# A change to a kernel

A Trainium2 kernel in raw Bass. Each change is traced through the code before it is run; then its result is given, and at the end why.

## The inputs

From the reference program:

~~~python
kernel_name = 'mk_gnn_preln_d4_gnn_r8_3bf275'
~~~

The reference program's inputs, by name, type and shape:

~~~text
x: float32 [6250, 64]
src: int32 [200000]
dst: int32 [200000]
edge_type_8: int32 [200000]
edge_weight: float32 [200000]
L0_gnn_w1: float32 [64, 64]
L0_gnn_b1: float32 [64]
L0_gnn_w2: float32 [64, 64]
L0_gnn_b2: float32 [64]
L1_gnn_W1: float32 [128, 64]
L1_gnn_b1: float32 [64]
L1_gnn_W2: float32 [64, 64]
L1_gnn_b2: float32 [64]
L2_gnn_W_self: float32 [64, 64]
L2_gnn_b_self: float32 [64]
L2_gnn_W_neigh: float32 [64, 64]
L2_gnn_b_neigh: float32 [64]
L3_gnn_basis1: float32 [4, 64, 64]
L3_gnn_comp1: float32 [8, 4]
L3_gnn_root1: float32 [64, 64]
L3_gnn_bias1: float32 [64]
L3_gnn_basis2: float32 [4, 64, 64]
L3_gnn_comp2: float32 [8, 4]
L3_gnn_root2: float32 [64, 64]
L3_gnn_bias2: float32 [64]
~~~

## The kernel

This version passes the check below. Parts that the changes do not touch are left out, as marked.

~~~python
import concourse.bass as bass
from concourse import mybir
from contextlib import ExitStack
N = 6250
E = 200000
D = 64
T = 8
NB = 4
P = 128
J = 50
NPAD = P * J
G = 4
# ... lines 13 to 18 left out
AW = D + T
JG = 10
NG = J // JG
# ... lines 22 to 24 left out
EPS = 1e-5
ROUND = 1.5 * 2.0 ** 23
def gnn_kernel(nc, x, src, dst, typ, wgt, dst_row, prev_row, typ_row,
# ... lines 28 to 34 left out
    AX = mybir.AxisListType
    tab = nc.dram_tensor("node_table", [NPAD, D], f32).ap()
# ... lines 37 to 41 left out
    with ExitStack() as ctx:
        def sb(name, shape, dt=f32):
            return ctx.enter_context(nc.sbuf_tensor(name, shape, dt))
        def sem(name):
            return ctx.enter_context(nc.semaphore(name))
# ... lines 47 to 52 left out
        xs = sb("xs", [P, J, D])
        hs = sb("hs", [P, J, D])
        ws = sb("ws", [P, J, D])
        es = sb("es", [P, J, D])
        rs = sb("rs", [P, J, D])
        ax = sb("ax", [P, J, AW])
        cnt = sb("cnt", [P, J, T])
        odeg = sb("odeg", [P, J])
        deg = sb("deg", [P, J])
        dmask = sb("dmask", [P, J])
        gcnf = sb("gcnf", [P, J])
        meanf = sb("meanf", [P, J])
        csum = sb("csum", [P, J])
        pre = sb("pre", [P, 1])
        st = [sb(f"st{n}", [P, J]) for n in range(3)]
# ... lines 68 to 71 left out
        dst_e, fa = part(es, 0), part(es, 1)
        fb, typ_e = part(rs, 0), part(rs, 1)
        row_d, row_p = part(ax, 0), part(ax, 1)
# ... lines 75 to 82 left out
        bd = {n: sb(f"bd_{n}", [P, P]) for n in ("g1", "g2", "ea", "eb", "sf", "ng", "r1", "r2")}
        bias = {n: sb(f"bias_{n}", [P, D]) for n in ("g1", "g2", "ea", "sf", "ng", "r1", "r2")}
        ew2 = sb("ew2", [D, D])
        eb2 = sb("eb2", [D, 1])
        wz = [sb(f"wz{n}", [P, 2, T * D]) for n in range(2)]
# ... lines 88 to 100 left out
        tsl = sb("tsl", [P, 2, JG * D])
        cuts = [K * G * AW, 2 * SC, 2 * SC, 2 * SC, 2 * SC]
        shared = sb("shared", [P, max(sum(cuts), 2 * 5 * T * D)])
        at = [sum(cuts[:n]) for n in range(len(cuts))]
# ... lines 105 to 107 left out
        ysl = shared[:, 0:2 * 5 * T * D].rearrange("p (b j n) -> p b j n", b=2, j=5)
# ... lines 109 to 113 left out
        def bank(n, w=512):
            return ps[:, 512 * n:512 * n + w]
        def wide(n):
            return ps[:, 1024 * n:1024 * n + JG * D]
        s_edge = sem("edges_loaded")
        s_x = sem("x_loaded")
# ... lines 120 to 133 left out
        s_tabrdy = sem("table_values_ready")
        s_tab = sem("table_written")
        s_tot = sem("partition_totals_ready")
        s_pre = sem("partition_prefix_summed")
# ... lines 138 to 144 stand in the diff
        s_turn = sem("rows_transposed")
        s_scan = sem("superchunks_scanned")
        s_back = sem("scans_transposed_back")
        s_evac = sem("scan_rows_evacuated")
# ... lines 149 to 159 left out
        s_lin = sem("node_features_ready")
        s_lt = sem("node_groups_transposed")
        s_lc = sem("node_transposes_copied")
# ... lines 163 to 173 stand in the diff
        s_go_pe = sem("products_begun")
        s_fin = sem("result_ready")
        s_out = sem("result_written")
        MLP = 1
        NPASS = 5
        idx_tab = [src_i, src_i, src_i, srct_i, srct_i]
# ... lines 180 to 189 stand in the diff
        def steps(eng, count, per, body, lag=0):
            for i in range(PEEL):
                for k in range(per):
# ... lines 193 to 203 left out
        n_w = 2 * len(bd) + len(bias) + 2 + 6 + 1
        block = ctx.enter_context(nc.Block())
        @block.sync
        def _(sp):
            sp.dma_start(src_i[:, 0:NCH], src).then_inc(s_edge, 16)
            sp.dma_start(xs[:, :, :], x.rearrange("(p j) d -> p j d", j=J)).then_inc(s_x, 16)
            sp.dma_start(row_d.bitcast(i32), dst_row).then_inc(s_row, 16)
            sp.dma_start(row_p.bitcast(i32), prev_row).then_inc(s_row, 16)
            sp.dma_start(row_t.bitcast(i32), typ_row).then_inc(s_row, 16)
            sp.dma_start(dst_e.bitcast(i32), dst).then_inc(s_row, 16)
            sp.dma_start(typ_e.bitcast(i32), typ).then_inc(s_row, 16)
            sp.wait_ge(s_flag, 1)
            pad = K * SC // P
            for row_dram, row in ((keep_d, keep_r), (typ_d, typ_r)):
                sp.dma_start(row_dram[0:EP].rearrange("(p m) -> p m", p=P), row).then_inc(s_rowd, 16)
                sp.dma_start(row_dram[EP:EP + K * SC].rearrange("(p m) -> p m", p=P), row[:, 0:pad]
                             ).then_inc(s_rowd, 16)
            sp.wait_ge(s_zs, 1)
            for n, (w, b) in {"g1": (gcn_w1, gcn_b1), "g2": (gcn_w2, gcn_b2),
                              "ea": (edge_w1[0:D, :], edge_b1), "eb": (edge_w1[D:2 * D, :], None),
                              "sf": (self_wT, self_b), "ng": (neigh_wT, neigh_b),
                              "r1": (root1, bias1), "r2": (root2, bias2)}.items():
                sp.dma_start(bd[n][0:D, 0:D], w).then_inc(s_w, 16)
                sp.dma_start(bd[n][D:P, D:P], w).then_inc(s_w, 16)
                if b is not None:
                    sp.dma_start(bias[n][:, :], b[None, :].to_broadcast([P, D])).then_inc(s_w, 16)
            sp.dma_start(ew2[:, :], edge_w2).then_inc(s_w, 16)
            sp.dma_start(eb2[:, :], edge_b2[:, None]).then_inc(s_w, 16)
            for n, (ba, co) in enumerate(((basis1, comp1), (basis2, comp2))):
                for h in range(2):
                    sp.dma_start(bas[n][D * h:D * h + D, :, :], ba.rearrange("b i o -> i b o")).then_inc(s_w, 16)
# ... lines 235 to 249 stand in the diff
                             ).then_inc(s_keep[k], 16)
                if q == MLP:
                    sp.dma_start(axe[:, k, :, :],
                                 spread[bass.ds(s * SC, SC), :].rearrange("(p g) d -> p g d", g=G)
                                 ).then_inc(s_axe[k], 16)
                    sp.dma_start(typb[D:AW, k, :], typ_d[bass.ds(s * SC, SC)][None, :].to_broadcast([T, SC])
                                 ).then_inc(s_axe[k], 16)
            def edge_pass(q):
                if q == MLP:
                    sp.wait_ge(s_scat, 16 * J)
                for k in range(K):
                    since(sp, s_keep[k], 16 * KEEPF * q)
                    loads(q, k, k)
                def step(s, i, k, live):
                    sp.wait_ge(s_evac, q * NS + s + 1)
                    sp.dma_start(scans[bass.ds(s * SC, SC), :].rearrange("(p g) d -> p g d", g=G),
# ... lines 266 to 289 stand in the diff
            for b in bd.values():
                nc.gpsimd.memset(b[:, :], 0.0)
            for w in wz:
# ... lines 293 to 303 left out
            nc.gpsimd.memset(lower[:, :], 0.0).then_inc(s_const, 1)
            pool.wait_ge(s_const, 1)
            nc.gpsimd.affine_select(out=ident[:, :], in_=ident[:, :], compare_op=ALU.not_equal, fill=1.0,
# ... lines 307 to 316 stand in the diff
                def step(s, i, k, live):
                    pool.wait_ge(s_idx, q * IDXF + s + 1)
                    since(pool, s_turn, q * NS + s - (K - 1))
                    pool.sem_inc(s_go_pool, 1)
                    for g in range(G):
                        nc.gpsimd.indirect_dma_start(gat[:, k, g, :], None, table[:, :],
                                                     bass.IndirectOffsetOnAxis(ap=idx[:, k, g:g + 1], axis=0)
# ... lines 324 to 326 left out
                    pool.wait_ge(s_dump[k], 16 * NI * (q + 1))
                if q == 0:
                    pool.wait_ge(s_endi, 1)
# ... lines 330 to 340 stand in the diff
                edge_pass(q)
        @block.scalar
        def _(act):
            act.wait_ge(s_zs, 1)
            for z in range(zero_parts):
# ... lines 346 to 369 stand in the diff
                    if q == MLP and live(0):
                        act.wait_ge(s_hsum, s + 1)
                        nc.scalar.activation(hsm[0:D, k % 2, :], hsm[0:D, k % 2, :], ACT.Relu).then_inc(s_relu, 1)
                    if q == MLP and live(1):
                        b = (k - 1) % 2
                        act.wait_ge(s_mlp, s)
                        since(act, s_scan, q * NS + s - 2)
                        nc.scalar.activation(zed[0:D, b, :], bank(6)[0:D, :], ACT.Relu,
                                             bias=eb2[:, 0:1]).then_inc(s_zed, 1)
                        act.wait_ge(s_wsum, s)
                        nc.scalar.copy(inv_s[:, bass.ds((s - 1) * G, G)], bank(7, G)).then_inc(s_wev, 1)
                    if live(lag):
                        i1, k1 = lagged(i, k, lag)
                        act.wait_ge(s_back, q * NS + s - lag + 1)
                        since(act, s_dump[k1], 16 * (q * NI + i1))
# ... lines 385 to 457 stand in the diff
                link(v.tensor_scalar(q, q, ROUND, None, ALU.subtract))
                link(v.scalar_tensor_tensor(out=r, in0=q, scalar=-float(J), in1=f, op0=ALU.mult, op1=ALU.add))
# ... lines 460 to 465 stand in the diff
            link(v.tensor_copy(hi_s[:, :], fb))
            v.scalar_tensor_tensor(out=srct_i[:, 0:NCH], in0=fa, scalar=float(T), in1=typ_e.bitcast(i32),
                                   op0=ALU.mult, op1=ALU.add)
            link(v.memset(odeg[:, :], 0.0))
            dve.wait_ge(s_const, 2)
            def count_sources(s, i, k, live):
                if live(0):
                    b = k % 2
                    since(dve, s_hist, s - 1)
                    for rows_, ids, vals, w in ((oh[:, b, :, :], iota_hi, hi_s, P), (ol[:, b, :, :], iota_lo, lo_s, J)):
                        last = v.tensor_tensor(rows_, ids[:, :, :],
                                               vals[:, bass.ds(s * HB, HB)].unsqueeze(1).to_broadcast([P, w, HB]),
                                               ALU.is_equal)
                    last.then_inc(s_oh, 1)
                if live(1):
                    dve.wait_ge(s_hist, s)
                    since(dve, s_histr, s - 1)
# ... lines 483 to 492 stand in the diff
            link(v.tensor_copy(fa, dst_e.bitcast(i32)))
            split(fa, fb, fa)
            v.tensor_copy(hi_s[:, :], fb)
            link(v.scalar_tensor_tensor(out=lo_s[:, :], in0=fa, scalar=float(T), in1=typ_e.bitcast(i32),
                                        op0=ALU.mult, op1=ALU.add))
# ... lines 498 to 500 left out
            link(v.tensor_tensor(bd["ea"][:, :], bd["ea"][:, :], bd["eb"][:, :], ALU.subtract))
            for n in range(2):
                for b in range(NB):
                    last = v.tensor_tensor(wprod[:, :, b, :], bas[n][:, b, :].unsqueeze(1).to_broadcast([P, T, D]),
                                           com[n][:, :, b:b + 1].to_broadcast([P, T, D]), ALU.mult)
                link(last)
                for h in range(2):
                    half = slice(D * h, D * h + D)
                    last = v.tensor_reduce(out=wz[n][half, h, :].rearrange("p (t o) -> p t o", t=T),
                                           in_=wprod[half, :, :, :].rearrange("p t b o -> p t o b"),
                                           axis=AX.X, op=ALU.add)
                link(last)
            def edge_pass(q):
# ... lines 514 to 517 left out
                def step(s, i, k, live):
                    b = k % 2
                    if live(0):
                        dve.wait_ge(s_gat[k], 16 * G * (q * NI + i + 1))
                        v.tensor_copy(idx[:, k, :], idx_tab[q][:, bass.ds((s + K) * G, G)]).then_inc(s_idx, 1)
                        if scale is not None:
                            v.tensor_tensor(gat[:, k, :, :], gat[:, k, :, :],
                                            scale[:, bass.ds(s * G, G)].unsqueeze(2).to_broadcast([P, G, D]),
                                            ALU.mult).then_inc(s_scl, 1)
                    if q == 0 and live(0):
                        since(dve, s_cc, s - 1)
                        v.tensor_tensor(oh[:, b, :, 0:G], iota_hi[:, :, 0:G],
                                        hi_s[:, bass.ds(s * G, G)].unsqueeze(1).to_broadcast([P, P, G]),
                                        ALU.is_equal)
                        v.tensor_tensor(olt[:, b, :, :], iota_lt[:, :, :],
                                        lo_s[:, bass.ds(s * G, G)].unsqueeze(1).to_broadcast([P, J * T, G]),
                                        ALU.is_equal).then_inc(s_coh, 1)
                    if q == MLP and live(0):
                        dve.wait_ge(s_turn, q * NS + s + 1)
                        dve.wait_ge(s_keep[k], 16 * (q * KEEPF + i + 1))
                        since(dve, s_fil, s)
                        v.tensor_tensor_scan(fil[0:AW, b, :], keep[:, k, :], bank(4 + b)[0:AW, :],
                                             fil[0:AW, 1 - b, SC - 1:SC], ALU.mult, ALU.add).then_inc(s_fil, 1)
                        dve.wait_ge(s_fil, s + 1)
                        since(dve, s_mlp, s - 1)
                        v.tensor_tensor(hsm[0:D, b, :], bank(b)[0:D, :], fil[0:D, b, :], ALU.add).then_inc(s_hsum, 1)
                        dve.wait_ge(s_axe[k], 32 * (i + 1))
                        since(dve, s_wsum, s - 1)
                        v.scalar_tensor_tensor(out=tpr[D:AW, b, :], in0=typb[D:AW, k, :], scalar=typc[D:AW, 0:1],
                                               in1=fil[D:AW, b, :], op0=ALU.is_equal, op1=ALU.mult
                                               ).then_inc(s_tpr, 1)
                    if q == 0 and live(1):
                        dve.wait_ge(s_cc, s)
                        since(dve, s_ccr, s - 1)
                        c = cnt[:, :, :].rearrange("p j t -> p (j t)")
                        v.tensor_tensor(c, c, bank(4 + (1 - b), J * T), ALU.add).then_inc(s_ccr, 1)
                    if live(1):
# ... lines 555 to 558 left out
                        else:
                            dve.wait_ge(s_turn, q * NS + s)
                            dve.wait_ge(s_keep[k1], 16 * (q * KEEPF + i1 + 1))
                            values, op = bank(1 - b)[0:D, :], ALU.add
                        since(dve, s_scan, q * NS + s - 1)
                        since(dve, s_back, q * NS + s - 2)
# ... lines 565 to 572 stand in the diff
            v.tensor_tensor_scan(csum[:, :], ones[:, :], deg[:, :], 0.0, ALU.mult, ALU.add).then_inc(s_tot, 1)
            link(v.tensor_scalar(dmask[:, :], deg[:, :], 1.0, None, ALU.min))
            dve.wait_ge(s_pre, 1)
            link(v.tensor_copy(pre[:, :], bank(6, 1)))
            link(v.tensor_scalar(csum[:, :], csum[:, :], pre[:, 0:1], None, ALU.add))
            v.tensor_scalar(end_i[:, :], csum[:, :], -1.0, 0.0, ALU.add, ALU.max).then_inc(s_endi, 1)
            link(v.tensor_tensor(st[2][:, :], csum[:, :], deg[:, :], ALU.subtract))
# ... lines 580 to 640 stand in the diff
            def count_sources(s, i, k, live):
                b = k % 2
                pe.wait_ge(s_oh, s + 1)
                since(pe, s_histr, s - 1)
                for c in range(HB):
                    last = nc.tensor.matmul(bank(b, J), oh[:, b, :, c], ol[:, b, :, c],
# ... lines 647 to 690 stand in the diff
                scaled = sum(w is not None for w in wgt_tab[:q])
                def by_edge(a, g):
                    return a.rearrange("d (p g) -> d g p", g=G)[:, g, :]
                def step(s, i, k, live):
                    b = k % 2
                    if live(0):
# ... lines 697 to 700 left out
                        if mlp:
                            since(pe, s_hsum, s - 1)
                        else:
                            since(pe, s_scan, q * NS + s - 1)
                        pe.sem_inc(s_go_pe, 1)
                        for g in range(G):
                            last = nc.tensor.transpose(by_edge(bank(b)[0:D, :], g), gat[:, k, g, :], ident[:, :])
                        if mlp:
                            pe.wait_ge(s_axe[k], 32 * (i + 1))
                            since(pe, s_tpr, s - 1)
                            pe.sem_inc(s_go_pe, 1)
                            for g in range(G):
                                last = nc.tensor.transpose(by_edge(bank(4 + b)[0:AW, :], g), axe[:, k, g, :],
                                                           ident[:, :])
                        last.then_inc(s_turn, 1)
                    if q == 0 and live(0):
                        pe.wait_ge(s_coh, s + 1)
                        since(pe, s_ccr, s - 1)
                        for g in range(G):
                            last = nc.tensor.matmul(bank(4 + b, J * T), oh[:, b, :, g], olt[:, b, :, g],
                                                    start=(g == 0), stop=(g == G - 1))
                        last.then_inc(s_cc, 1)
                    if mlp and live(1):
                        pe.wait_ge(s_relu, s)
                        since(pe, s_zed, s - 1)
                        pe.sem_inc(s_go_pe, 1)
                        nc.tensor.matmul(bank(6)[0:D, :], ew2[:, :], hsm[0:D, 1 - b, :],
                                         start=True, stop=True).then_inc(s_mlp, 1)
                        pe.wait_ge(s_tpr, s)
                        since(pe, s_wev, s - 1)
                        for g in range(G):
                            last = nc.tensor.matmul(bank(7)[:, g:g + 1], by_edge(tpr[D:AW, 1 - b, :], g),
                                                    ones[D:AW, 0:1], start=True, stop=True)
                        last.then_inc(s_wsum, 1)
                    if live(lag):
                        b1 = (k - lag) % 2
                        pe.wait_ge(s_scan, q * NS + s - lag + 1)
                        since(pe, s_evac, q * NS + s - lag - 1)
                        pe.sem_inc(s_go_pe, 1)
                        for g in range(G):
                            last = nc.tensor.transpose(bank(2 + b1)[:, g * D:g * D + D],
                                                       by_edge(scn[:, b1, :], g), ident[0:D, 0:D])
                        last.then_inc(s_back, 1)
                steps(pe, NI, K, step, lag)
# ... lines 745 to 771 stand in the diff
    import concourse.bacc as _bacc
    from concourse import mybir as _mybir
    from concourse.bass_utils import run_bass_kernel_spmd as _run
# ... lines 775 to 782 left out
    before = _np.concatenate([_np.full(1, -1, dst.dtype), dst[:-1]])
    x = _np.concatenate([a["x"], _np.zeros((NPAD - N, D), a["x"].dtype)])
    data = [
        ("x", x), ("src", by_superchunk(src)), ("dst", by_superchunk(dst)), ("typ", by_superchunk(typ)),
        ("wgt", by_superchunk(pad(a["edge_weight"], 0))),
        ("dst_row", dst.reshape(P, NCH)), ("prev_row", before.reshape(P, NCH)), ("typ_row", typ.reshape(P, NCH)),
# ... lines 789 to 797 left out
    for name, value in data:
        arrays[f"in_{name}"] = _np.ascontiguousarray(value)
        args.append(nc.dram_tensor(f"in_{name}", value.shape, _mybir.dt.from_np(value.dtype), kind="ExternalInput").ap())
    out = nc.dram_tensor("out_0", (N, D), _mybir.dt.float32, kind="ExternalOutput").ap()
# ... lines 802 to 804 left out
~~~

## The check

Each version is built for the chip and then run in the instruction-level simulator with its race detector on. The run must end, and the outputs must be finite and agree with the reference within bounds. A version can fail by a data race, a semaphore race, a deadlock, NaN or inf, wrong values, a read of memory that it has not written, or a refusal by the build. The simulator fills memory that was never written with NaN and refuses most reads of bytes that still belong to an earlier tile.

## Change 1, to the kernel above

~~~diff
--- before.py
+++ after.py
@@ -138,7 +138,7 @@
         s_endi = sem("end_index_ready")
         s_sprd = sem("spread_rows_ready")
         s_scat = sem("spread_rows_scattered")
-        s_ends = sem("end_rows_gathered")
+        s_ends = [sem(f"end_rows_gathered{g}") for g in range(NG)]
         s_idx = sem("index_slots_filled")
         s_gat = [sem(f"rows_gathered{k}") for k in range(K)]
         s_scl = sem("rows_scaled")
@@ -163,11 +163,12 @@
         s_lm = sem("node_groups_multiplied")
         s_le = sem("node_products_read")
         s_ym = sem("typed_columns_multiplied")
-        s_yv = sem("typed_columns_read_by_vector")
-        s_ya = sem("typed_columns_read_by_scalar")
+        s_ya = sem("typed_columns_read")
         s_yd = [sem(f"typed_rows_written{k}") for k in range(2)]
         s_sq = sem("sqrt_input_ready")
         s_rt = sem("sqrt_done")
+        s_mean = sem("means_of_x_ready")
+        s_cen = sem("x_centred_and_squared")
         s_gi = sem("gelu_input_ready")
         s_go = sem("gelu_done")
         s_go_pool = sem("gathers_begun")
@@ -180,10 +181,39 @@
         wgt_tab = [None, None, wgt_s, inv_s, inv_s]
         IDXF = NS + K
         KEEPF = NI + 1
-        LIN = ["g1", "g2", "ea", "eb", "sf", "ng", "y0", "r1", "y1", "r2"]
-        HY = J // 2
-        def plain_before(n):
-            return sum(not m.startswith("y") for m in LIN[:n])
+        ORDER_T, ORDER_M = [], []
+        for t in range(NG + 2):
+            for name, g in (("g2", t - 1), ("ab", t - 2), ("g1", t)):
+                if 0 <= g < NG:
+                    ORDER_T.append((name, g))
+                    ORDER_M += [("ea", g), ("eb", g)] if name == "ab" else [(name, g)]
+        ORDER_T += [("sf", g) for g in range(NG)]
+        ORDER_M += [("sf", g) for g in range(NG)]
+        for t in range(NG + 1):
+            if t > 0:
+                ORDER_T.append(("y0", t - 1))
+            if t < NG:
+                ORDER_T.append(("ng", t))
+                ORDER_M.append(("ng", t))
+            if t > 0:
+                ORDER_M.append(("y0", t - 1))
+        for name in ("r1", "y1", "r2"):
+            ORDER_T += [(name, g) for g in range(NG)]
+            ORDER_M += [(name, g) for g in range(NG)]
+        BY_VECTOR = [key for key in ORDER_T if key[0] != "g2"]
+        PLAIN = [key for key in ORDER_M if key[0] not in ("y0", "y1")]
+        def product_slot(key):
+            return 3 if key[0] in ("ng", "r1", "r2") else 2 + PLAIN.index(key) % 2
+        def slot_read(key):
+            before = [n for n, other in enumerate(PLAIN[:PLAIN.index(key)]) if product_slot(other) == product_slot(key)]
+            return before[-1] + 1 if before else 0
+        def features_used(c):
+            if c < 2:
+                return 0
+            name, g = ORDER_T[c - 2]
+            return ORDER_M.index(("eb" if name == "ab" else name, g)) + 1
+        def plain_until(name):
+            return max(n for n, key in enumerate(PLAIN) if key[0] == name) + 1
         def since(eng, semaphore, value):
             if not isinstance(value, int) or value > 0:
                 eng.wait_ge(semaphore, value)
@@ -235,15 +265,16 @@
                 sp.dma_start(com[n][:, :, :], co[None, :, :].to_broadcast([P, T, NB])).then_inc(s_w, 16)
             sp.dma_start(wgt_s[:, :], wgt).then_inc(s_w, 16)
             sp.wait_ge(s_rowd, 64)
-            def table(q, rows):
-                sp.wait_ge(s_tabrdy, q + 1)
-                sp.dma_start(tab.rearrange("(p j) d -> p j d", j=J), rows[:, :, :]).then_inc(s_tab, 16)
+            def table(q, rows, parts):
+                for g in range(parts):
+                    c = slice(g * J // parts, (g + 1) * J // parts)
+                    sp.wait_ge(s_tabrdy, 1 + (q - 1) * NG + g + 1 if q else 1)
+                    sp.dma_start(tab.rearrange("(p j) d -> p j d", j=J)[:, c, :], rows[:, c, :]).then_inc(s_tab, 16)
             def typed_table(m):
                 rows = ytab.rearrange("(p j t) d -> p j (t d)", j=J, t=T)
                 for y in range(J // 5):
                     c = 5 * y + 5
-                    sp.wait_ge(s_yv, m * HY + (c + 1) // 2)
-                    sp.wait_ge(s_ya, m * HY + c // 2)
+                    sp.wait_ge(s_ya, m * J + c)
                     sp.dma_start(rows[:, 5 * y:c, :], ysl[:, y % 2, :, :]).then_inc(s_yd[y % 2], 16)
             def loads(q, s, k):
                 sp.dma_start(keep[:, k, :], keep_d[bass.ds(s * SC, SC)][None, :].to_broadcast([AW, SC])
@@ -266,24 +297,26 @@
                                  dmp[:, k, :, :]).then_inc(s_dump[k], 16)
                     loads(q, s + K, k)
                 steps(sp, NI, K, step)
-            table(0, ws)
+            table(0, ws, 1)
             edge_pass(0)
-            table(1, ws)
+            table(1, ws, NG)
             edge_pass(1)
             for k in range(K):
                 sp.wait_ge(s_axe[k], 32 * KEEPF)
-            table(2, hs)
+            table(2, hs, NG)
             edge_pass(2)
             typed_table(0)
             edge_pass(3)
             typed_table(1)
             edge_pass(4)
-            sp.wait_ge(s_fin, 1)
-            sp.dma_start(out.rearrange("(p j) d -> p j d", j=J), ws[0:N // J, :, :]).then_inc(s_out, 16)
+            for g in range(NG):
+                c = slice(g * JG, g * JG + JG)
+                sp.wait_ge(s_fin, g + 1)
+                sp.dma_start(out.rearrange("(p j) d -> p j d", j=J)[:, c, :], ws[0:N // J, c, :]).then_inc(s_out, 16)
             for k in range(K):
                 sp.wait_ge(s_dump[k], 16 * NI * NPASS)
                 sp.wait_ge(s_keep[k], 16 * KEEPF * NPASS)
-            sp.wait_ge(s_out, 16)
+            sp.wait_ge(s_out, 16 * NG)
         @block.gpsimd
         def _(pool):
             nc.gpsimd.memset(zero[:, :], 0.0)
@@ -307,10 +340,15 @@
                                     base=0, pattern=[[-1, P]], channel_multiplier=1)
             nc.gpsimd.affine_select(out=lower[:, :], in_=lower[:, :], compare_op=ALU.is_ge, fill=1.0,
                                     base=0, pattern=[[-1, P]], channel_multiplier=1).then_inc(s_const, 1)
+            pool.wait_ge(s_mean, 1)
+            nc.gpsimd.tensor_tensor(hs[:, :, :], xs[:, :, :], st[2][:, :].unsqueeze(2).to_broadcast([P, J, D]),
+                                    ALU.subtract).then_inc(s_cen, 1)
+            pool.wait_ge(s_cen, 1)
+            nc.gpsimd.tensor_tensor(ws[:, :, :], hs[:, :, :], hs[:, :, :], ALU.mult).then_inc(s_cen, 1)
             def edge_pass(q):
                 table = tab if q < 3 else ytab
                 if q < 3:
-                    pool.wait_ge(s_tab, 16 * (q + 1))
+                    pool.wait_ge(s_tab, 16 * (1 + q * NG))
                 else:
                     for y in range(2):
                         pool.wait_ge(s_yd[y], 16 * NG * (q - 2))
@@ -330,11 +368,12 @@
                 for j in range(J):
                     nc.gpsimd.indirect_dma_start(es[:, j, :], None, scans[:, :],
                                                  bass.IndirectOffsetOnAxis(ap=end_i[:, j:j + 1], axis=0)
-                                                 ).then_inc(s_ends, 16)
+                                                 ).then_inc(s_ends[j // JG], 16)
             edge_pass(0)
-            pool.wait_ge(s_sprd, 1)
             pool.wait_ge(s_zero, 16 * zero_parts)
             for j in range(J):
+                if j % JG == 0:
+                    pool.wait_ge(s_sprd, j // JG + 1)
                 nc.gpsimd.indirect_dma_start(spread[:, :], bass.IndirectOffsetOnAxis(ap=start_i[:, j:j + 1], axis=0),
                                              ax[:, j, :], None).then_inc(s_scat, 16)
             for q in range(1, NPASS):
@@ -346,24 +385,24 @@
                 r = min(zero_per, zero_rows - z * zero_per)
                 act.dma_start(spread[z * zero_per:z * zero_per + r, :].rearrange("(p r) d -> p (r d)", p=P),
                               zero[:, 0:r // P * AW]).then_inc(s_zero, 16)
-            def root(n):
-                act.wait_ge(s_sq, n + 1)
-                nc.scalar.activation(st[1][:, :], st[0][:, :], ACT.Sqrt).then_inc(s_rt, 1)
-            def keep_transposed(c):
+            roots = [0]
+            def root(c=slice(0, J)):
+                roots[0] += 1
+                act.wait_ge(s_sq, roots[0])
+                nc.scalar.activation(st[1][:, c], st[0][:, c], ACT.Sqrt).then_inc(s_rt, 1)
+            def keep_transposed(name, g):
+                c = ORDER_T.index((name, g))
                 act.wait_ge(s_lt, c + 1)
-                since(act, s_lm, c - 1)
+                since(act, s_lm, features_used(c))
                 nc.scalar.copy(tsl[:, c % 2, :], wide(c % 2)).then_inc(s_lc, 1)
-            def product(n):
-                for g in range(NG):
-                    keep_transposed(n * NG + g)
-            def typed(n, m):
-                for g in range(NG):
-                    keep_transposed(n * NG + g)
-                    for j in range(g * JG + 1, g * JG + JG, 2):
-                        act.wait_ge(s_ym, m * J + j + 1)
-                        y = j // 5
-                        since(act, s_yd[y % 2], 16 * (m * NG + y // 2))
-                        nc.scalar.copy(ysl[:, y % 2, j % 5, :], bank(4 + j % 4)).then_inc(s_ya, 1)
+            def typed(m, g):
+                for j in range(g * JG, g * JG + JG):
+                    act.wait_ge(s_ym, m * J + j + 1)
+                    y = j // 5
+                    since(act, s_yd[y % 2], 16 * (m * NG + y // 2))
+                    nc.scalar.copy(ysl[:, y % 2, j % 5, :], bank(4 + j % 2)).then_inc(s_ya, 1)
+            def group(g):
+                return slice(g * JG, g * JG + JG)
             def edge_pass(q):
                 lag = 2 if q == MLP else 1
                 def step(s, i, k, live):
@@ -385,73 +424,87 @@
                         nc.scalar.copy(dmp[:, k1, :, :].rearrange("p g d -> p (g d)"),
                                        bank(2 + k1 % 2, G * D)).then_inc(s_evac, 1)
                 steps(act, NI, K, step, lag)
-            root(0)
-            root(1)
+            root()
+            root()
             act.wait_ge(s_w, 16 * n_w)
             edge_pass(0)
-            root(2)
-            product(0)
-            act.wait_ge(s_gi, 1)
-            nc.scalar.activation(hs[:, :, :], hs[:, :, :], ACT.Gelu).then_inc(s_go, 1)
-            product(1)
-            root(3)
-            product(2)
-            product(3)
+            root()
+            for t in range(NG + 2):
+                if 0 <= t - 1 < NG:
+                    keep_transposed("g2", t - 1)
+                if 0 <= t - 2 < NG:
+                    keep_transposed("ab", t - 2)
+                if 0 <= t - 1 < NG:
+                    root(group(t - 1))
+                if t < NG:
+                    keep_transposed("g1", t)
+                    act.wait_ge(s_gi, t + 1)
+                    nc.scalar.activation(hs[:, group(t), :], hs[:, group(t), :], ACT.Gelu).then_inc(s_go, 1)
             edge_pass(1)
-            root(4)
-            product(4)
+            for g in range(NG):
+                root(group(g))
+            for g in range(NG):
+                keep_transposed("sf", g)
             edge_pass(2)
-            product(5)
-            root(5)
-            typed(6, 0)
-            product(7)
+            for t in range(NG + 1):
+                if t > 0:
+                    keep_transposed("y0", t - 1)
+                if t < NG:
+                    keep_transposed("ng", t)
+                    root(group(t))
+                if t > 0:
+                    typed(0, t - 1)
+            for g in range(NG):
+                keep_transposed("r1", g)
             edge_pass(3)
-            typed(8, 1)
-            product(9)
+            for g in range(NG):
+                keep_transposed("y1", g)
+                typed(1, g)
+            for g in range(NG):
+                keep_transposed("r2", g)
             edge_pass(4)
             act.wait_ge(s_zero, 16 * zero_parts)
         @block.vector
         def _(dve):
             v = nc.vector
-            chained, roots, lins = [0], [0], [0]
+            chained, roots = [0], [0]
             def link(ins):
                 chained[0] += 1
                 ins.then_inc(s_v, 1)
                 dve.wait_ge(s_v, chained[0])
-            def rsqrt(result, made):
+            def root_input(made):
                 made.then_inc(s_sq, 1)
+            def rsqrt(result, c=slice(0, J)):
                 roots[0] += 1
                 dve.wait_ge(s_rt, roots[0])
-                link(v.reciprocal(result, st[1][:, :]))
-            def cols(a, w=D):
-                return a.unsqueeze(2).to_broadcast([P, J, w])
+                link(v.reciprocal(result, st[1][:, c]))
+            def cols(a, w=J):
+                return a.unsqueeze(2).to_broadcast([P, w, D])
             def rows(a, n=J):
                 return a[:, :].unsqueeze(1).to_broadcast([P, n, D])
-            def layernorm(last):
-                link(v.tensor_reduce(out=st[0][:, :], in_=xs[:, :, :], axis=AX.X, op=ALU.add))
-                link(v.tensor_scalar(st[2][:, :], st[0][:, :], 1.0 / D, None, ALU.mult))
-                link(v.tensor_tensor(hs[:, :, :], xs[:, :, :], cols(st[2][:, :]), ALU.subtract))
-                link(v.tensor_tensor(ws[:, :, :], hs[:, :, :], hs[:, :, :], ALU.mult))
-                link(v.tensor_reduce(out=st[0][:, :], in_=ws[:, :, :], axis=AX.X, op=ALU.add))
-                rsqrt(st[2][:, :], v.tensor_scalar(st[0][:, :], st[0][:, :], 1.0 / D, EPS, ALU.mult, ALU.add))
-                last(v.scalar_tensor_tensor(out=hs[:, :, :], in0=hs[:, :, :], scalar=0.0,
-                                            in1=cols(st[2][:, :]), op0=ALU.max, op1=ALU.mult))
-            def features(ins):
-                ins.then_inc(s_lin, 1)
-            def product(n, write, first=None):
+            def group(g):
+                return slice(g * JG, g * JG + JG)
+            def centre(c):
+                link(v.tensor_reduce(out=st[0][:, c], in_=xs[:, c, :], axis=AX.X, op=ALU.add))
+                link(v.tensor_scalar(st[2][:, c], st[0][:, c], 1.0 / D, None, ALU.mult))
+                link(v.tensor_tensor(hs[:, c, :], xs[:, c, :], cols(st[2][:, c], JG), ALU.subtract))
+                link(v.tensor_tensor(ws[:, c, :], hs[:, c, :], hs[:, c, :], ALU.mult))
+                link(v.tensor_reduce(out=st[0][:, c], in_=ws[:, c, :], axis=AX.X, op=ALU.add))
+                root_input(v.tensor_scalar(st[0][:, c], st[0][:, c], 1.0 / D, EPS, ALU.mult, ALU.add))
+            def norm(c):
+                rsqrt(st[2][:, c], c)
+                return v.scalar_tensor_tensor(out=hs[:, c, :], in0=hs[:, c, :], scalar=0.0,
+                                              in1=cols(st[2][:, c], JG), op0=ALU.max, op1=ALU.mult)
+            def product(name, g, write):
+                key = (name, g)
+                dve.wait_ge(s_lm, ORDER_M.index(key) + 1)
+                write(group(g), wide(product_slot(key)).rearrange("p (j d) -> p j d", d=D)).then_inc(s_le, 1)
+            def products(name, write):
                 for g in range(NG):
-                    o = plain_before(n) * NG + g
-                    dve.wait_ge(s_lm, n * NG + g + 1)
-                    write(slice(g * JG, g * JG + JG), wide(2 + o % 2).rearrange("p (j d) -> p j d", d=D)
-                          ).then_inc(s_le, 1)
-                dve.wait_ge(s_le, (plain_before(n) + 1) * NG)
-            def typed(n, m):
-                for g in range(NG):
-                    for j in range(g * JG, g * JG + JG, 2):
-                        dve.wait_ge(s_ym, m * J + j + 1)
-                        y = j // 5
-                        since(dve, s_yd[y % 2], 16 * (m * NG + y // 2))
-                        v.tensor_copy(ysl[:, y % 2, j % 5, :], bank(4 + j % 4)).then_inc(s_yv, 1)
+                    product(name, g, write)
+                dve.wait_ge(s_le, plain_until(name))
+            def end_rows(q, g):
+                dve.wait_ge(s_ends[g], 16 * JG * (q + 1))
             def split(f, q, r):
                 link(v.tensor_scalar(q, f, 1.0 / J, -(J - 1) / (2.0 * J), ALU.mult, ALU.add))
                 link(v.tensor_scalar(q, q, ROUND, None, ALU.add))
@@ -460,6 +513,9 @@
             dve.wait_ge(s_row, 80)
             v.tensor_tensor(keep_r, row_d.bitcast(i32), row_p.bitcast(i32), ALU.is_equal)
             v.tensor_copy(typ_r, row_t.bitcast(i32)).then_inc(s_flag, 1)
+            dve.wait_ge(s_x, 16)
+            link(v.tensor_reduce(out=st[0][:, :], in_=xs[:, :, :], axis=AX.X, op=ALU.add))
+            v.tensor_scalar(st[2][:, :], st[0][:, :], 1.0 / D, None, ALU.mult).then_inc(s_mean, 1)
             dve.wait_ge(s_edge, 16)
             link(v.tensor_copy(fa, src_i[:, 0:NCH]))
             split(fa, fb, lo_s[:, :])
@@ -483,10 +539,15 @@
                     v.tensor_tensor(odeg[:, :], odeg[:, :], bank((k - 1) % 2, J), ALU.add).then_inc(s_histr, 1)
             steps(dve, NHB // 2, 2, count_sources, 1)
             dve.wait_ge(s_histr, NHB)
-            rsqrt(odeg[:, :], v.tensor_scalar(st[0][:, :], odeg[:, :], 1.0, None, ALU.max))
-            dve.wait_ge(s_x, 16)
-            layernorm(link)
-            v.tensor_tensor(ws[:, :, :], hs[:, :, :], cols(odeg[:, :]), ALU.mult).then_inc(s_tabrdy, 1)
+            dve.wait_ge(s_cen, 2)
+            link(v.tensor_reduce(out=st[0][:, :], in_=ws[:, :, :], axis=AX.X, op=ALU.add))
+            root_input(v.tensor_scalar(st[0][:, :], st[0][:, :], 1.0 / D, EPS, ALU.mult, ALU.add))
+            rsqrt(st[2][:, :])
+            root_input(v.tensor_scalar(st[0][:, :], odeg[:, :], 1.0, None, ALU.max))
+            rsqrt(odeg[:, :])
+            link(v.tensor_tensor(odeg[:, :], odeg[:, :], st[2][:, :], ALU.mult))
+            v.scalar_tensor_tensor(out=ws[:, :, :], in0=hs[:, :, :], scalar=0.0, in1=cols(odeg[:, :]),
+                                   op0=ALU.max, op1=ALU.mult).then_inc(s_tabrdy, 1)
             def fill_index(q):
                 v.tensor_copy(idx[:, :, :].rearrange("p k g -> p (k g)"), idx_tab[q][:, 0:K * G]).then_inc(s_idx, K)
             fill_index(0)
@@ -565,8 +626,6 @@
                         v.tensor_tensor_scan(scn[:, 1 - b, :], keep[0:D, k1, :], values,
                                              scn[:, b, SC - 1:SC], ALU.mult, op).then_inc(s_scan, 1)
                 steps(dve, NI, K, step, 1)
-            def pass_ends(q):
-                dve.wait_ge(s_ends, 16 * J * (q + 1))
             edge_pass(0)
             dve.wait_ge(s_ccr, NS)
             link(v.tensor_reduce(out=deg[:, :], in_=cnt[:, :, :], axis=AX.X, op=ALU.add))
@@ -580,61 +639,85 @@
             link(v.tensor_tensor(st[2][:, :], st[2][:, :], nid[:, :], ALU.subtract))
             link(v.tensor_tensor(st[2][:, :], st[2][:, :], dmask[:, :], ALU.mult))
             link(v.tensor_tensor(start_i[:, :], st[2][:, :], nid[:, :], ALU.add))
-            rsqrt(gcnf[:, :], v.tensor_scalar(st[0][:, :], deg[:, :], 1.0, None, ALU.max))
+            root_input(v.tensor_scalar(st[0][:, :], deg[:, :], 1.0, None, ALU.max))
+            rsqrt(gcnf[:, :])
             link(v.tensor_tensor(gcnf[:, :], gcnf[:, :], dmask[:, :], ALU.mult))
             link(v.reciprocal(meanf[:, :], st[0][:, :]))
             link(v.tensor_tensor(meanf[:, :], meanf[:, :], dmask[:, :], ALU.mult))
             link(v.tensor_scalar(cnt[:, :, :], cnt[:, :, :], 1.0, None, ALU.max))
             link(v.reciprocal(ax[:, :, D:AW], cnt[:, :, :]))
             link(v.tensor_tensor(xs[:, :, :], xs[:, :, :], rows(bias["g2"]), ALU.add))
-            pass_ends(0)
-            features(v.tensor_tensor(ws[:, :, :], es[:, :, :], cols(gcnf[:, :]), ALU.mult))
-            product(0, lambda c, o: v.tensor_tensor(hs[:, c, :], o, rows(bias["g1"], JG), ALU.add))
-            dve.sem_inc(s_gi, 1)
-            dve.wait_ge(s_go, 1)
-            dve.sem_inc(s_lin, 1)
-            product(1, lambda c, o: v.tensor_tensor(xs[:, c, :], o, xs[:, c, :], ALU.add))
-            layernorm(features)
-            product(2, lambda c, o: v.tensor_tensor(ax[:, c, 0:D], o, rows(bias["ea"], JG), ALU.add))
-            dve.sem_inc(s_sprd, 1)
-            dve.sem_inc(s_lin, 1)
-            product(3, lambda c, o: v.tensor_copy(ws[:, c, :], o))
-            dve.sem_inc(s_tabrdy, 1)
+            for t in range(NG + 2):
+                if 0 <= t - 2 < NG:
+                    norm(group(t - 2)).then_inc(s_lin, 1)
+                if 0 <= t - 1 < NG:
+                    c = group(t - 1)
+                    product("g2", t - 1, lambda c, o: v.tensor_tensor(xs[:, c, :], o, xs[:, c, :], ALU.add))
+                    dve.wait_ge(s_le, PLAIN.index(("g2", t - 1)) + 1)
+                    centre(c)
+                if 0 <= t - 2 < NG:
+                    product("ea", t - 2, lambda c, o: v.tensor_tensor(ax[:, c, 0:D], o, rows(bias["ea"], JG), ALU.add))
+                    product("eb", t - 2, lambda c, o: v.tensor_copy(ws[:, c, :], o))
+                    dve.wait_ge(s_le, PLAIN.index(("eb", t - 2)) + 1)
+                    dve.sem_inc(s_sprd, 1)
+                    dve.sem_inc(s_tabrdy, 1)
+                if t < NG:
+                    c = group(t)
+                    end_rows(0, t)
+                    v.tensor_tensor(ws[:, c, :], es[:, c, :], cols(gcnf[:, c], JG), ALU.mult).then_inc(s_lin, 1)
+                    product("g1", t, lambda c, o: v.tensor_tensor(hs[:, c, :], o, rows(bias["g1"], JG), ALU.add))
+                    dve.wait_ge(s_le, PLAIN.index(("g1", t)) + 1)
+                    dve.sem_inc(s_gi, 1)
             fill_index(1)
             edge_pass(1)
-            pass_ends(1)
-            link(v.tensor_tensor(es[:, :, :], es[:, :, :], cols(dmask[:, :]), ALU.mult))
-            link(v.tensor_tensor(xs[:, :, :], xs[:, :, :], es[:, :, :], ALU.add))
-            layernorm(lambda ins: ins.then_inc(s_tabrdy, 1))
+            for t in range(NG + 1):
+                if t > 0:
+                    norm(group(t - 1)).then_inc(s_tabrdy, 1)
+                if t < NG:
+                    c = group(t)
+                    end_rows(1, t)
+                    link(v.tensor_tensor(es[:, c, :], es[:, c, :], cols(dmask[:, c], JG), ALU.mult))
+                    link(v.tensor_tensor(xs[:, c, :], xs[:, c, :], es[:, c, :], ALU.add))
+                    centre(c)
             fill_index(2)
-            dve.wait_ge(s_tabrdy, 3)
-            dve.sem_inc(s_lin, 1)
-            product(4, lambda c, o: v.tensor_tensor(rs[:, c, :], o, rows(bias["sf"], JG), ALU.add))
+            dve.wait_ge(s_tabrdy, 1 + 2 * NG)
+            dve.sem_inc(s_lin, NG)
+            products("sf", lambda c, o: v.tensor_tensor(rs[:, c, :], o, rows(bias["sf"], JG), ALU.add))
             link(v.tensor_tensor(xs[:, :, :], xs[:, :, :], rs[:, :, :], ALU.add))
             link(v.tensor_tensor(xs[:, :, :], xs[:, :, :], rows(bias["ng"]), ALU.add))
             edge_pass(2)
-            pass_ends(2)
-            features(v.tensor_tensor(ws[:, :, :], es[:, :, :], cols(meanf[:, :]), ALU.mult))
-            product(5, lambda c, o: v.tensor_tensor(xs[:, c, :], o, xs[:, c, :], ALU.add))
-            layernorm(features)
-            typed(6, 0)
+            for t in range(NG + 1):
+                if t > 0:
+                    norm(group(t - 1)).then_inc(s_lin, 1)
+                if t < NG:
+                    c = group(t)
+                    end_rows(2, t)
+                    v.tensor_tensor(ws[:, c, :], es[:, c, :], cols(meanf[:, c], JG), ALU.mult).then_inc(s_lin, 1)
+                    product("ng", t, lambda c, o: v.tensor_tensor(xs[:, c, :], o, xs[:, c, :], ALU.add))
+                    dve.wait_ge(s_le, PLAIN.index(("ng", t)) + 1)
+                    centre(c)
             fill_index(3)
-            dve.sem_inc(s_lin, 1)
-            product(7, lambda c, o: v.tensor_tensor(rs[:, c, :], o, rows(bias["r1"], JG), ALU.add))
+            dve.wait_ge(s_lin, BY_VECTOR.index(("r1", 0)))
+            dve.sem_inc(s_lin, NG)
+            products("r1", lambda c, o: v.tensor_tensor(rs[:, c, :], o, rows(bias["r1"], JG), ALU.add))
             edge_pass(3)
-            pass_ends(3)
-            link(v.tensor_tensor(es[:, :, :], es[:, :, :], cols(dmask[:, :]), ALU.mult))
-            link(v.tensor_tensor(es[:, :, :], es[:, :, :], rs[:, :, :], ALU.add))
-            features(v.tensor_scalar(hs[:, :, :], es[:, :, :], 0.0, None, ALU.max))
-            typed(8, 1)
+            for t in range(NG):
+                c = group(t)
+                end_rows(3, t)
+                link(v.tensor_tensor(es[:, c, :], es[:, c, :], cols(dmask[:, c], JG), ALU.mult))
+                link(v.tensor_tensor(es[:, c, :], es[:, c, :], rs[:, c, :], ALU.add))
+                v.tensor_scalar(hs[:, c, :], es[:, c, :], 0.0, None, ALU.max).then_inc(s_lin, 1)
             fill_index(4)
-            dve.sem_inc(s_lin, 1)
-            product(9, lambda c, o: v.tensor_tensor(rs[:, c, :], o, rows(bias["r2"], JG), ALU.add))
+            dve.wait_ge(s_lin, BY_VECTOR.index(("r2", 0)))
+            dve.sem_inc(s_lin, NG)
+            products("r2", lambda c, o: v.tensor_tensor(rs[:, c, :], o, rows(bias["r2"], JG), ALU.add))
             link(v.tensor_tensor(xs[:, :, :], xs[:, :, :], rs[:, :, :], ALU.add))
             edge_pass(4)
-            pass_ends(4)
-            link(v.tensor_tensor(es[:, :, :], es[:, :, :], cols(dmask[:, :]), ALU.mult))
-            v.tensor_tensor(ws[:, :, :], es[:, :, :], xs[:, :, :], ALU.add).then_inc(s_fin, 1)
+            for t in range(NG):
+                c = group(t)
+                end_rows(4, t)
+                link(v.tensor_tensor(es[:, c, :], es[:, c, :], cols(dmask[:, c], JG), ALU.mult))
+                v.tensor_tensor(ws[:, c, :], es[:, c, :], xs[:, c, :], ALU.add).then_inc(s_fin, 1)
         @block.tensor
         def _(pe):
             pe.wait_ge(s_const, 2)
@@ -647,44 +730,45 @@
                                             start=(c == 0), stop=(c == HB - 1))
                 last.then_inc(s_hist, 1)
             steps(pe, NHB // 2, 2, count_sources)
-            def transpose_group(rows, n, g):
-                c = n * NG + g
+            def turn(name, g, rows):
+                key = (name, g)
+                c = ORDER_T.index(key)
+                if name == "g2":
+                    pe.wait_ge(s_go, g + 1)
+                else:
+                    pe.wait_ge(s_lin, BY_VECTOR.index(key) + 1)
                 since(pe, s_lc, c - 1)
                 for q in range(JG // 2):
                     last = nc.tensor.transpose(wide(c % 2)[:, q * P:q * P + P],
                                                rows[:, g * JG + 2 * q:g * JG + 2 * q + 2, :].rearrange("p j d -> p (j d)"),
                                                ident[:, :])
                 last.then_inc(s_lt, 1)
-            def product(n, rows):
-                w = bd[LIN[n]]
-                pe.wait_ge(s_lin, n + 1)
-                for g in range(NG + 1):
-                    if g < NG:
-                        transpose_group(rows, n, g)
-                    if g > 0:
-                        c = n * NG + g - 1
-                        o = plain_before(n) * NG + g - 1
-                        pe.wait_ge(s_lc, c + 1)
-                        since(pe, s_le, o - 1)
-                        for q in range(JG // 2):
-                            last = nc.tensor.matmul(wide(2 + o % 2)[:, q * P:q * P + P],
-                                                    tsl[:, c % 2, q * P:q * P + P], w[:, :], start=True, stop=True)
-                        last.then_inc(s_lm, 1)
-            def typed(n, m, rows):
-                pe.wait_ge(s_lin, n + 1)
+            def multiply(name, g, features=None):
+                key = (name, g)
+                c = ORDER_T.index((features or name, g))
+                pe.wait_ge(s_lc, c + 1)
+                since(pe, s_le, slot_read(key))
+                for q in range(JG // 2):
+                    last = nc.tensor.matmul(wide(product_slot(key))[:, q * P:q * P + P],
+                                            tsl[:, c % 2, q * P:q * P + P], bd[name][:, :], start=True, stop=True)
+                last.then_inc(s_lm, 1)
+            def products(name, rows):
+                turn(name, 0, rows)
                 for g in range(NG):
-                    c = n * NG + g
-                    transpose_group(rows, n, g)
-                    pe.wait_ge(s_lc, c + 1)
-                    for j in range(g * JG, g * JG + JG):
-                        if j >= 4:
-                            pe.wait_ge(s_yv if j % 2 == 0 else s_ya, m * HY + (j - 4) // 2 + 1)
-                        q = (j - g * JG) // 2
-                        last = nc.tensor.matmul(bank(4 + j % 4), tsl[:, c % 2, q * P:q * P + P],
-                                                wz[m][:, j % 2, :], start=True, stop=True)
-                        last.then_inc(s_ym, 1)
-                    pe.wait_ge(s_ym, m * J + g * JG + JG)
-                    pe.sem_inc(s_lm, 1)
+                    if g + 1 < NG:
+                        turn(name, g + 1, rows)
+                    multiply(name, g)
+            def typed(m, g):
+                c = ORDER_T.index((f"y{m}", g))
+                pe.wait_ge(s_lc, c + 1)
+                for j in range(g * JG, g * JG + JG):
+                    since(pe, s_ya, m * J + j - 1)
+                    q = (j - g * JG) // 2
+                    last = nc.tensor.matmul(bank(4 + j % 2), tsl[:, c % 2, q * P:q * P + P],
+                                            wz[m][:, j % 2, :], start=True, stop=True)
+                    last.then_inc(s_ym, 1)
+                pe.wait_ge(s_ym, m * J + g * JG + JG)
+                pe.sem_inc(s_lm, 1)
             def edge_pass(q):
                 mlp = q == MLP
                 lag = 2 if mlp else 1
@@ -745,27 +829,42 @@
             edge_pass(0)
             pe.wait_ge(s_tot, 1)
             nc.tensor.matmul(bank(6, 1), lower[:, :], csum[:, J - 1:J], start=True, stop=True).then_inc(s_pre, 1)
-            product(0, ws)
-            product(1, hs)
-            product(2, hs)
-            product(3, hs)
-            pe.wait_ge(s_le, NG * plain_before(4))
+            for t in range(NG + 2):
+                if 0 <= t - 1 < NG:
+                    turn("g2", t - 1, hs)
+                if 0 <= t - 2 < NG:
+                    turn("ab", t - 2, hs)
+                if 0 <= t - 1 < NG:
+                    multiply("g2", t - 1)
+                if 0 <= t - 2 < NG:
+                    multiply("ea", t - 2, "ab")
+                    multiply("eb", t - 2, "ab")
+                if t < NG:
+                    turn("g1", t, ws)
+                    multiply("g1", t)
+            pe.wait_ge(s_le, plain_until("eb"))
             edge_pass(1)
-            product(4, hs)
-            pe.wait_ge(s_le, NG * plain_before(5))
+            products("sf", hs)
+            pe.wait_ge(s_le, plain_until("sf"))
             edge_pass(2)
-            product(5, ws)
-            typed(6, 0, hs)
-            pe.wait_ge(s_yv, HY)
-            pe.wait_ge(s_ya, HY)
-            product(7, hs)
-            pe.wait_ge(s_le, NG * plain_before(8))
+            for t in range(NG + 1):
+                if t > 0:
+                    turn("y0", t - 1, hs)
+                if t < NG:
+                    turn("ng", t, ws)
+                    multiply("ng", t)
+                if t > 0:
+                    typed(0, t - 1)
+            products("r1", hs)
+            pe.wait_ge(s_le, plain_until("r1"))
+            pe.wait_ge(s_ya, J)
             edge_pass(3)
-            typed(8, 1, hs)
-            pe.wait_ge(s_yv, 2 * HY)
-            pe.wait_ge(s_ya, 2 * HY)
-            product(9, hs)
-            pe.wait_ge(s_le, NG * plain_before(10))
+            for g in range(NG):
+                turn("y1", g, hs)
+                typed(1, g)
+            products("r2", hs)
+            pe.wait_ge(s_le, plain_until("r2"))
+            pe.wait_ge(s_ya, 2 * J)
             edge_pass(4)
 def kernel(**inputs):
     import numpy as _np
~~~

### Trace

1. Hunks in order.
 - `s_ends` becomes five semaphores; `s_yv` goes; `s_mean` and `s_cen` are new.
 - `ORDER_T`, `ORDER_M`, `BY_VECTOR`, `PLAIN` and slot helpers replace `LIN`.
 - Sync: tables 1 and 2 and the output go in five column groups; `typed_table` waits only on `s_ya`.
 - GpSimd: centres and squares x into `hs`, `ws`; new `s_tab` counts; scatters wait on `s_sprd` per group.
 - Scalar, vector, tensor: node phases pipelined by group of ten columns; typed products use banks 4 and 5 only.

2. Early layernorm. Vector waits `s_x` 16, links the sum into `st[0]`, writes `st[2]` and increments `s_mean`. Pool waits `s_mean` 1, writes `hs`, waits `s_cen` 1, writes `ws`. Vector waits `s_cen` 2 before it reads `ws` or rewrites `st[2]`. All operands are SBUF, legal for GpSimd. The self-wait gives the order that the Trainium skill's GPSIMD page demands between Pool instructions when cores differ. Does Pool stall another engine? Both `s_const` increments precede the `s_mean` wait, and vector reaches `s_mean` after `s_row` and `s_x`, whose DMAs sync issues first. No cycle. Whether `hs` or `ws` is aliased by a counting buffer stands in left-out lines, and nothing printed shows it.

3. Arithmetic of table 0: `odeg` becomes rsqrt(odeg) times 1/std, then `ws = max(hs,0)*odeg`. In both versions the max comes before the multiplications, so the value equals the old one up to rounding. `root_input` 1 (variance) is linked through `rsqrt` before `root_input` 2 rewrites `st[0]`; scalar's two `root()` calls match.

4. Counts. `s_tab`: 1+5+5 DMAs; Pool waits 16, 96, 176, always the full total. `s_tabrdy`: table 1 waits 2..6, table 2 waits 7..11; vector gives 1, five `sem_inc`, five from `norm`. `s_ends[g]`: ten gathers, 160(q+1), full totals. `s_out` 80. All close.

5. Transposition order. `ORDER_T` begins g1_0, g2_0, g1_1, g2_1, ab_0, g1_2. Tensor at t=2 runs `turn` g2_1, ab_0, then multiplies g2_1, ea_0, eb_0, then g1_2. Scalar copies g2_1, ab_0, runs `root(group(1))`, copies g1_2, gelu 2. `BY_VECTOR` is g1_0, g1_1, ab_0, g1_2; vector at t=2 increments `s_lin` by norm(0) to 3, then `ws` group 2 to 4. Order agrees.

6. Deadlock at t=2? Tensor's g2_1 turn needs `s_go` 2, given by scalar at the end of t=1. ab_0 needs norm(0), which needs root(group 0), run by scalar at t=1 after centre(0). Scalar's root(group 1) needs centre(1), which needs the g2_1 product, whose `s_lc` was already given. g1_2's copy follows. At t=6 only ab_4, ea_4, eb_4 remain, and root(group 4) ran at t=5. No cycle.

7. Buffer reuse. `tsl[c%2]` waits `features_used(c)`: for g1_2 (c=5) that is g2_1; for an entry two after ab it is eb, the later of the two users. `wide(c%2)` is rewritten after `s_lc` c-1, the copy of c-2. Product slots: PLAIN index 0..5 alternates slots 2, 3; `slot_read` takes the last earlier user, and vector raises `s_le` in PLAIN order g2, ea, eb, g1. Closed.

8. In-place groups. `ws[c]` is g1 input, then squares in `centre`, then the eb result. The squares overwrite it after g2's `s_lm`, which follows the g1 product, so the transposes have read it. `hs[c]`: g1 result, gelu, g2 read, centred, normed, ab read; each step follows an `s_lm` or `s_go` chain. `centre` waits `s_le` for the xs write. `sem_inc` on `s_sprd`, `s_tabrdy` and `s_gi` could outrun the writes, as the Trainium skill's PSUM page warns for sequencer instructions; the `s_le` wait before each closes that.

9. Table 1 DMA reads `ws` groups while vector runs on. Later writes to `ws` come in pass 1's `centre`, after gathers that waited `s_tab` 96. Table 2 reads `hs` until `s_tab` 176, and pass 2 rewrites `hs` after that. Writing `tab` early: vector has waited every `s_gat` of the pass first.

10. Scatter: `s_sprd` j//10+1 covers ax columns 0:D of the group; reciprocals D:AW and `start_i` were linked. End gathers precede it on Pool, and vector needs those only.

11. ng/y0 phase. `ORDER_T`: ng_0, y0_0, ng_1, y0_1; `ORDER_M`: ng_0, ng_1, y0_0. Tensor at t=1: turn y0_0, turn ng_1, multiply ng_1, typed y0_0. Scalar: copy y0_0, copy ng_1, root(group 1), typed copies. Root needs centre(1), needing ng_1's `s_lm`, already issued; then `s_ya` frees tensor's j=2. At t=2 copying y0_1 waits y0_0's `s_lm`, raised by `sem_inc` after `s_ym` 10. Could that `sem_inc` meet ng_1's increment unordered? j=2 needs `s_ya`, behind root(1), behind vector's `s_lm` wait for ng_1. Ordered.

12. Banks: ng, r1, r2 use slot 3, banks 6 and 7; typed uses 4 and 5; turns use 0–3. Disjoint. typed j waits `s_ya` m*50+j-1, so the copy of j-2 is done. sf's slot 2 was drained by the `plain_until("sf")` wait. `ysl[y%2]` waits 16*(m*5+y//2); ten blocks, five per parity, matching Pool's 16*NG*(q-2). MLP tenants of `shared` end before sync's table 2 DMAs, which follow the `s_axe` waits.

13. `s_lin` totals: 10 + 5 sf + 10 = 25, the index of r1_0; then 5+5 gives 35 for r2_0. The bulk `sem_inc` for sf follows products whose `s_lm` consumed all prior values. Semaphore count grows by five.

14. Output: `ws` group g is written with `s_fin` g+1, then DMA; earlier `ws` readers are long ordered.

15. No fault appears. The riskiest access is `ws[:, c, :]`, reused three ways per group; vector's `s_lm` waits close it. Remaining doubt is aliasing in left-out lines. Forecast: it passes.

Verdict before the run: it passes the check (chance of passing: 77 in 100).

### Result

The version passed the check.

## Why change 1 passed

A near version failed with a semaphore race:

~~~text
SemaphoreRace: PE (I-6885) waits for semaphore $158 node_features_ready >= 25, which can be met by DVE (I-4981) (incremented it to 25) and also by DVE (I-4983) (incremented it to 30): on hardware the wait may pass after either.
~~~

From that version to this one:

~~~diff
--- before.py
+++ after.py
@@ -698,4 +698,5 @@
                     centre(c)
             fill_index(3)
+            dve.wait_ge(s_lin, BY_VECTOR.index(("r1", 0)))
             dve.sem_inc(s_lin, NG)
             products("r1", lambda c, o: v.tensor_tensor(rs[:, c, :], o, rows(bias["r1"], JG), ALU.add))
@@ -708,4 +709,5 @@
                 v.tensor_scalar(hs[:, c, :], es[:, c, :], 0.0, None, ALU.max).then_inc(s_lin, 1)
             fill_index(4)
+            dve.wait_ge(s_lin, BY_VECTOR.index(("r2", 0)))
             dve.sem_inc(s_lin, NG)
             products("r2", lambda c, o: v.tensor_tensor(rs[:, c, :], o, rows(bias["r2"], JG), ALU.add))
~~~

The pass turns on `s_lin`, raised both by vector instructions on completion and by sequencer `dve.sem_inc(s_lin, NG)`.

The vector entries of `ORDER_T` give 10 (`g1`, `ab`), 5 (`sf`), 10 (`ng`, `y0`), so the last `norm(group(t - 1)).then_inc(s_lin, 1)` makes 25. The tensor engine's turn of `y0` group 4 waits exactly `BY_VECTOR.index(key) + 1`, 25. Without a wait, `dve.sem_inc(s_lin, NG)` can fire while that `norm` is in flight: 24 + 5 = 29 already meets 25, and `hs` may be transposed before it is written.

The message names this wait: DVE I-4981 raises to 25, I-4983 to 30; these are likely the `norm` and the `sem_inc`. The added `dve.wait_ge(s_lin, BY_VECTOR.index(("r1", 0)))` waits for 25 first. The `r2` line does the same at 35; its race without the line was not run.

The rule, that an increment which a wait does not count, but which could meet it in place of one that it counts, must be ordered after that wait or after the increments that it counts, fits the message. The Trainium skill's PSUM page says a sequencer increment is no completion signal. In the old kernel vector's `typed(6, 0)` waited on `s_ym`, behind the features, before its `sem_inc`; this change moved those copies to scalar.

On a chip. No chip run of this version is shown, and a pass in the simulator leaves that open.

The trace in hindsight. The forecast was right. Step 13 comes nearest to deciding it.

Step 13 counts 25 and 35 correctly and calls them the indices of `r1` and `r2`, but never says that the two `dve.wait_ge(s_lin, ...)` lines hold back the bulk `sem_inc`. It argues the ordering only for `sf`. Step 8 applies the sequencer-increment warning to `s_sprd`, `s_tabrdy` and `s_gi`, and does not carry it to `s_lin`, where the near version broke. Step 11 does test two increments of `s_lm` against each other, soundly.

Steps 2 and 15 leave aliasing of `hs` and `ws` to left-out lines; the result settles that doubt for the simulator.

To carry over. When a change moves work to another engine, check each bulk `sem_inc` on a semaphore that earlier instructions of the same engine raise on completion: a wait that used to sit between them may have gone with the moved work.
